# Masked cross-attention and a gated feed-forward block with table-decoded weights

A Trainium2 kernel in Tile, and a series of changes to it. Each change is traced through the code, then its result is given.

The kernel normalises `x` along `T`, projects queries, keys and values, and runs 64 units of four heads (`NU = 2 * NK`) through two passes of `scores`: the first finds each row's maximum, the second feeds `Exp` and `apply_v`. The tables `lumps` and `after` place the projections, DRAM round trips, denominators and residual adds at numbered steps, and `tc.manual_schedule()` keeps each engine's instructions in the order in which the code writes them. Tags in the pools share slots, and the dependencies between accesses to a tile supply the semaphores. Meanwhile VectorE decodes feed-forward weights from 16-entry table indices by bit masks and `copy_predicated`. The second part computes gate and up products, `Silu`, and the down product for eight blocks of 512 rows, and adds the residual from `x2_d`.

## The inputs

The reference program's inputs, by name, type and shape:

~~~text
x: float32 [16, 256, 512]
ctx_2048: float32 [16, 256, 512]
mask_Bx1x2048_fk1: float32 [16, 1, 512]
L0_xattn_Wq: float32 [256, 256]
L0_xattn_bq: float32 [256]
L0_xattn_Wk: float32 [256, 256]
L0_xattn_bk: float32 [256]
L0_xattn_Wv: float32 [256, 256]
L0_xattn_bv: float32 [256]
L0_ffn_lut: float32 [16]
L0_ffn_gate_idx: int32 [1376, 512]
L0_ffn_up_idx: int32 [1376, 512]
L0_ffn_down_idx: int32 [512, 1376]
~~~

## The kernel

This version passes the check below.

~~~python
from collections import defaultdict
from contextlib import ExitStack
import concourse.bass as bass
import concourse.tile as tile
from concourse import mybir
from concourse.masks import make_identity
from concourse._compat import with_exitstack
F32 = mybir.dt.float32
I32 = mybir.dt.int32
AF = mybir.ActivationFunctionType
ALU = mybir.AluOpType
AX = mybir.AxisListType
PSUM = bass.MemoryType.PSUM
DRAM = bass.MemoryType.DRAM
@with_exitstack
def kernel_body(
    ctx: ExitStack,
    tc: tile.TileContext,
    x: bass.AP,
    src: bass.AP,
    mask: bass.AP,
    wqT: bass.AP,
    bq: bass.AP,
    wkT: bass.AP,
    bk: bass.AP,
    wvT: bass.AP,
    bv: bass.AP,
    lut: bass.AP,
    gate_idxT: bass.AP,
    up_idxT: bass.AP,
    down_idxT: bass.AP,
    out: bass.AP,
):
    nc = tc.nc
    P = 128
    B, C, T = x.shape
    HEADS, D = 16, 16
    LUT = lut.shape[0]
    INTER = gate_idxT.shape[1]
    NEG = 1.0e6
    EPS = 1e-5
    QK = 0.25
    NCH = T // P
    NCC = C // P
    NK = B * NCC
    NU = 2 * NK
    NH = T // P
    NO = (INTER + P - 1) // P
    AHEAD = 7
    NSTEP = NCH * NU
    PIECE = INTER // 4
    ctx.enter_context(tc.manual_schedule())
    cpool = ctx.enter_context(tc.tile_pool(name="const", bufs=1))
    wpool = ctx.enter_context(tc.tile_pool(name="ffnw", bufs=1))
    rpool = ctx.enter_context(tc.tile_pool(name="res", bufs=2))
    xpool = ctx.enter_context(tc.tile_pool(name="xT", bufs=3))
    dpool = ctx.enter_context(tc.tile_pool(name="dram", bufs=1, space=DRAM))
    ps_a = ctx.enter_context(tc.tile_pool(name="ps_a", bufs=2, space=PSUM))
    ps_b = ctx.enter_context(tc.tile_pool(name="ps_b", bufs=4, space=PSUM))
    ident = cpool.tile([P, P], F32, tag="ident", name="ident")
    make_identity(nc, ident)
    eps = cpool.tile([P, 1], F32, tag="eps", name="eps")
    nc.vector.memset(eps, EPS)
    lut_b = cpool.tile([P, LUT], F32, tag="lut", name="lut_b")
    lut_x = cpool.tile([P, LUT // 2], I32, tag="lutx", name="lut_x")
    wg = wpool.tile([P, NH, INTER], F32, tag="wg", name="wg")
    wu = wpool.tile([P, NH, INTER], F32, tag="wu", name="wu")
    x2_d = [dpool.tile([P, T], F32, tag=f"x2_{k}", name=f"x2_{k}") for k in range(NK)]
    def row_stats(pool, mv, xt, name):
        st = pool.tile([P, 6], F32, tag="bn", name=f"bn_{name}")
        nc.vector.bn_stats(st, xt)
        nc.vector.bn_aggr(mv, st)
    def row_rstd(mv, rstd, nmr):
        nc.scalar.activation(rstd, mv[:, :, 1], AF.Sqrt, bias=eps)
        nc.vector.reciprocal(rstd, rstd)
        nc.vector.scalar_tensor_tensor(nmr, mv[:, :, 0], -1.0, rstd, ALU.mult, ALU.mult)
    lut_i = lut_b.bitcast(I32)
    def look_up(pool, dst, it, name):
        rows, n = it.shape
        v = nc.vector
        def new(tag):
            return pool.tile([P, n], I32, tag=tag, name=f"{tag}_{name}")[:rows]
        m, ops = [], []
        def low():
            m.append(new("b0"))
            v.tensor_scalar(m[0], it, 31, 31, ALU.logical_shift_left, ALU.arith_shift_right)
        def bit(i):
            m.append(new(f"b{i}"))
            v.tensor_scalar(m[i], it, 1 << i, None, ALU.bitwise_and)
        ops.append(low)
        for i in range(1, 4):
            ops.append(lambda i=i: bit(i))
        d = dst.bitcast(I32)
        got = {}
        def leaf(k, to):
            a, c = lut_x[:rows, k : k + 1], lut_i[:rows, 2 * k : 2 * k + 1]
            v.tensor_scalar(to, m[0], a, c, ALU.bitwise_and, ALU.bitwise_xor)
            got[k] = to
        def join(level, k, k2):
            v.copy_predicated(got[k], m[level], got[k2])
        ops.append(lambda: leaf(0, d))
        ops.append(lambda: leaf(1, new("ta")))
        ops.append(lambda: join(1, 0, 1))
        ops.append(lambda: leaf(2, new("tb")))
        ops.append(lambda: leaf(3, new("ta")))
        ops.append(lambda: join(1, 2, 3))
        ops.append(lambda: join(2, 0, 2))
        ops.append(lambda: leaf(4, new("tb")))
        ops.append(lambda: leaf(5, new("ta")))
        ops.append(lambda: join(1, 4, 5))
        ops.append(lambda: leaf(6, new("tc")))
        ops.append(lambda: leaf(7, new("ta")))
        ops.append(lambda: join(1, 6, 7))
        ops.append(lambda: join(2, 4, 6))
        ops.append(lambda: join(3, 0, 4))
        return ops
    xTs = {}
    def load_x2(pool, n, t):
        xt = pool.tile([P, T], F32, tag="x2", name=f"x2_{n}_{t}", bufs=4)
        nc.sync.dma_start(xt, x2_d[4 * n + t])
        return xt
    def prep_stats(pool, n):
        mv = pool.tile([P, 4, 2], F32, tag="mv", name=f"mv_{n}")
        rstd = pool.tile([P, 4], F32, tag="rs", name=f"rs_{n}")
        nmr = pool.tile([P, 4], F32, tag="nr", name=f"nr_{n}")
        xts = [load_x2(pool, n, t) for t in range(4)]
        for t in range(4):
            row_stats(pool, mv[:, t, :], xts[t], f"f{n}_{t}")
        row_rstd(mv, rstd, nmr)
        xTs[n] = xpool.tile([P, NH, 4 * P], F32, tag="xT", name=f"xT_{n}")
        xns = {}
        def norm(t):
            xns[t] = pool.tile([P, T], F32, tag="xn2", name=f"xn2_{n}_{t}", bufs=2)
            nc.vector.tensor_scalar(
                xns[t], xts[t], rstd[:, t : t + 1], nmr[:, t : t + 1], ALU.mult, ALU.add
            )
        def turn(t):
            pt = ps_b.tile([P, 512], F32, tag="b", name=f"pt_{n}_{t}")
            xn = xns.pop(t)
            for h in range(NH):
                nc.tensor.transpose(
                    pt[:, h * P : (h + 1) * P], xn[:, h * P : (h + 1) * P], ident
                )
            nc.scalar.copy(
                xTs[n][:, :, t * P : (t + 1) * P], pt.rearrange("p (h r) -> p h r", r=P)
            )
        return norm, turn
    with ExitStack() as att:
        ac = att.enter_context(tc.tile_pool(name="att_const", bufs=1))
        p1 = att.enter_context(tc.tile_pool(name="att1", bufs=1))
        p2 = att.enter_context(tc.tile_pool(name="att2", bufs=2))
        pp = att.enter_context(tc.tile_pool(name="att_p", bufs=3))
        lp = att.enter_context(tc.tile_pool(name="lookup", bufs=1))
        wq = ac.tile([P, NCC, C], F32, tag="wq", name="wq")
        wk = ac.tile([P, NCC, C], F32, tag="wk", name="wk")
        wv = ac.tile([P, NCC, C], F32, tag="wv", name="wv")
        bvb = ac.tile([P, C], F32, tag="bvb", name="bvb")
        rows = ac.tile([B * NCH + 2 * NCC, P], F32, tag="rows", name="rows")
        cols = ac.tile([P, B * NCH + 2 * NCC], F32, tag="cols", name="cols")
        bqc = cols[:, B * NCH : B * NCH + NCC]
        bkc = cols[:, B * NCH + NCC : B * NCH + 2 * NCC]
        mrows = ac.tile([P, T], F32, tag="mrows", name="mrows")
        mq16, mk16 = mrows[0:B], mrows[32 : 32 + B]
        zeros, ones = mrows[64:80], mrows[96:104]
        mcomp = ac.tile([P, B, 32], F32, tag="mcomp", name="mcomp")
        mv1 = ac.tile([P, NK, 2], F32, tag="mv1", name="mv1")
        rstd1 = ac.tile([P, NK], F32, tag="rstd1", name="rstd1")
        nmr1 = ac.tile([P, NK], F32, tag="nmr1", name="nmr1")
        qps = [ac.tile([P, T], F32, tag=f"qp{i}", name=f"qp{i}") for i in range(4)]
        kps = [ac.tile([P, T], F32, tag=f"kp{i}", name=f"kp{i}") for i in range(4)]
        vas = [ac.tile([P, NCH, HEADS, 32], F32, tag=f"va{i}", name=f"va{i}") for i in range(2)]
        qds = [dpool.tile([8, 32, T], F32, tag=f"qd{i}", name=f"qd{i}") for i in range(2)]
        kds = [dpool.tile([8, 32, T], F32, tag=f"kd{i}", name=f"kd{i}") for i in range(2)]
        def eight(row):
            return row.rearrange("p (o t) -> p o t", o=1).to_broadcast([1, 8, T])
        def stats1(b):
            for o in range(NCC):
                xs = rpool.tile([P, T], F32, tag="x2", name=f"xs_{b}_{o}", bufs=4)
                nc.sync.dma_start(xs, x[b, o * P : (o + 1) * P, :])
                row_stats(p2, mv1[:, b * NCC + o, :], xs, f"a{b}_{o}")
        def rstd1_of(lo, hi):
            at = slice(lo * NCC, hi * NCC)
            row_rstd(mv1[:, at, :], rstd1[:, at], nmr1[:, at])
        inp = {}
        def load_b(b):
            xn = p2.tile([P, NCC, T], F32, tag="xn", name=f"xn_{b}")
            nc.sync.dma_start(xn, x[b].rearrange("(o p) t -> p o t", p=P))
            cx = p2.tile([P, NCC, T], F32, tag="ctx", name=f"ctx_{b}")
            nc.sync.dma_start(cx, src[b].rearrange("(o p) t -> p o t", p=P))
            mb = p2.tile([P, T], F32, tag="mb", name=f"mb_{b}")
            nc.sync.dma_start(mb, mask[b, 0].partition_broadcast(P))
            inp[b] = (cx, xn, mb)
        def norm1(b, eng):
            xn = inp[b][1]
            for o in range(NCC):
                i = b * NCC + o
                eng.tensor_scalar(
                    xn[:, o, :], xn[:, o, :], rstd1[:, i : i + 1], nmr1[:, i : i + 1],
                    ALU.mult, ALU.add,
                )
        nc.gpsimd.memset(zeros, 0.0)
        nc.gpsimd.memset(ones, 1.0)
        nc.gpsimd.dma_start(
            rows[0 : B * NCH], mask.rearrange("b o (c p) -> (b o c) p", p=P)
        )
        for i, w in enumerate((bq, bk)):
            at = B * NCH + NCC * i
            nc.gpsimd.dma_start(rows[at : at + NCC], w.rearrange("(o p) -> o p", p=P))
        nc.gpsimd.dma_start(mq16, mask[:, 0, :])
        nc.gpsimd.dma_start(mk16, mask[:, 0, :])
        load_b(0)
        nc.sync.dma_start(wk, wkT.rearrange("(o p) n -> p o n", p=P))
        nc.sync.dma_start(wq, wqT.rearrange("(o p) n -> p o n", p=P))
        for i in range(2):
            for d in (qds[i], kds[i]):
                nc.sync.dma_start(
                    d[:, 16:32, :].rearrange("h r t -> r h t"),
                    zeros.rearrange("r (o t) -> r o t", o=1).to_broadcast([16, 8, T]),
                )
            nc.sync.dma_start(kds[i][:, 17, :], ones)
        nc.sync.dma_start(wv, wvT.rearrange("(o p) n -> p o n", p=P))
        nc.sync.dma_start(bvb, bv.partition_broadcast(P))
        nc.sync.dma_start(lut_b, lut.partition_broadcast(P))
        for t in vas:
            nc.gpsimd.memset(t, 1.0)
        for h in range(8):
            nc.gpsimd.dma_start(
                mcomp[16 * h : 16 * (h + 1)], mask[:, 0, :].rearrange("b (a f) -> a b f", f=32)
            )
        for o in range(NCC):
            row_stats(p2, mv1[:, o, :], inp[0][1][:, o, :], f"a0_{o}")
        rstd1_of(0, 1)
        norm1(0, nc.vector)
        nc.vector.tensor_scalar(mq16, mq16, NEG, None, ALU.mult)
        nc.vector.tensor_scalar(mk16, mk16, -1.0, None, ALU.add)
        pc = ps_b.tile([P, 512], F32, tag="b", name="pcols")
        n = B * NCH + 2 * NCC
        nc.tensor.transpose(pc[:, :n], rows, ident[:n, :n])
        nc.vector.tensor_copy(cols, pc[:, :n])
        nc.vector.tensor_scalar(bqc, bqc, QK, None, ALU.mult)
        def lut_diff():
            pairs = lut_i.rearrange("p (k two) -> p two k", two=2)
            nc.vector.tensor_tensor(lut_x, pairs[:, 0], pairs[:, 1], ALU.bitwise_xor)
        nat = {}
        def project(k, which):
            b, oc = divmod(k, NCC)
            cx, xn, mb = inp[b]
            w, src_t = (wk, cx) if which == "k" else (wq, xn)
            ps = ps_b.tile([P, 512], F32, tag="b", name=f"p{which}_{k}")
            for o in range(NCC):
                nc.tensor.matmul(
                    ps, w[:, o, oc * P : (oc + 1) * P], src_t[:, o, :],
                    start=(o == 0), stop=(o == NCC - 1),
                )
            t = p1.tile([P, T], F32, tag=f"nat{which}", name=f"nat{which}_{k}")
            if which == "k":
                nc.scalar.activation(t, ps, AF.Identity, bias=bkc[:, oc : oc + 1])
            else:
                nc.scalar.activation(t, ps, AF.Identity, bias=bqc[:, oc : oc + 1], scale=QK)
            nc.gpsimd.tensor_tensor(t, t, mb, ALU.mult)
            nat[which, k] = t
        def send(k, which):
            b = k // NCC
            d, m16 = (kds, mk16) if which == "k" else (qds, mq16)
            nc.sync.dma_start(d[k % 2][:, 16, :], eight(m16[b : b + 1]))
            nc.sync.dma_start(d[k % 2][:, 0:16, :], nat.pop((which, k)))
        def fetch(k, e):
            i = 2 * (k % 2) + e
            for d, tiles in ((kds, kps), (qds, qps)):
                nc.sync.dma_start(tiles[i], d[k % 2].rearrange("(j e) r t -> e j r t", e=2)[e])
        def project_v(k, i):
            b, half = divmod(k, 2)
            cx = inp[b][0]
            c = 2 * half + i
            ps = ps_b.tile([P, 512], F32, tag="b", name=f"pv_{b}_{c}")
            for o in range(NCC):
                nc.tensor.matmul(
                    ps[:, :C], cx[:, o, c * P : (c + 1) * P], wv[:, o, :],
                    start=(o == 0), stop=(o == NCC - 1),
                )
            vt = p2.tile([P, C], F32, tag="vt", name=f"vt_{b}_{c}")
            nc.scalar.copy(vt, ps[:, :C])
            nc.gpsimd.tensor_tensor(vt, vt, bvb, ALU.add)
            v4 = vt.rearrange("p (h e d) -> p e h d", e=2, d=D)
            a4 = vas[b % 2][:, c].rearrange("p (h e) d -> p e h d", e=2)
            m = cols[:, b * NCH + c : b * NCH + c + 1]
            for e in range(2):
                nc.gpsimd.tensor_scalar(
                    a4[:, e, :, 16 * e : 16 * e + 16], v4[:, e], m, None, ALU.mult
                )
        nms, pts, us = {}, {}, {}
        def scores(sa, sb):
            ua, ca = divmod(sa, NCH) if sa is not None else (None, None)
            ub, cb = divmod(sb, NCH) if sb is not None else (None, None)
            if ca == 0:
                nms[ua] = p2.tile([P, 4, NCH], F32, tag="nm", name=f"nm_{ua}")
            if sb is not None:
                pts[sb] = pp.tile([P, 4, T], F32, tag="pt", name=f"pt_{ub}_{cb}")
            pairs = []
            for half in range(2):
                pa = None
                pbs = {}
                if sa is not None:
                    pa = ps_a.tile([P, 2, 512], F32, tag="a", name=f"pa_{ua}_{ca}_{half}")
                for jj in range(2):
                    if sa is not None:
                        j = 2 * half + jj
                        at = slice(32 * j, 32 * j + 32)
                        nc.tensor.matmul(
                            pa[:, jj, :], qps[ua % 4][at, ca * P : (ca + 1) * P],
                            kps[ua % 4][at, :], start=True, stop=True,
                        )
                    if sb is not None:
                        j = 2 * (1 - half) + jj
                        at = slice(32 * j, 32 * j + 32)
                        pb = ps_b.tile([P, 512], F32, tag="b", name=f"pb_{ub}_{cb}_{j}")
                        nc.tensor.matmul(
                            pb, kps[ub % 4][at, cb * P : (cb + 1) * P],
                            qps[ub % 4][at, :], start=True, stop=True,
                        )
                        pbs[j] = pb
                pairs.append((half, pa, pbs))
            for half, pa, pbs in pairs:
                if pa is not None:
                    nc.vector.tensor_reduce(
                        nms[ua][:, 2 * half : 2 * half + 2, ca], pa, AX.X, ALU.max, negate=True
                    )
                for j, pb in pbs.items():
                    nc.scalar.activation(pts[sb][:, j, :], pb, AF.Exp)
        def turn_max(u):
            ps = ps_b.tile([P, 512], F32, tag="b", name=f"pmx_{u}")
            nm = nms.pop(u).rearrange("p j c -> p (j c)")
            nc.tensor.transpose(ps[: 4 * NCH, :P], nm, ident)
            mx = p2.tile([4 * NCH, P], F32, tag="mx", name=f"mx_{u}")
            nc.scalar.copy(mx, ps[: 4 * NCH, :P])
            nc.sync.dma_start(
                qps[u % 4][17 : P : 32, :].rearrange("j (c t) -> j c t", t=P), mx
            )
        def apply_v(u, half):
            k, e = divmod(u, 2)
            b, oc = divmod(k, NCC)
            ps = ps_b.tile([P, 512], F32, tag="b", name=f"pv_{u}_{half}")
            for i in range(2):
                c = 2 * half + i
                pt = pts.pop(NCH * u + c)
                for j in range(4):
                    nc.tensor.matmul(
                        ps[32 * j : 32 * j + 32, :], vas[b % 2][:, c, 8 * oc + 2 * j + e, :],
                        pt[:, j, :], start=(i == 0), stop=(i == 1),
                    )
            us[u, half] = rpool.tile([P, T], F32, tag=f"us{half}", name=f"us_{u}_{half}", bufs=3 - 2 * half)
            nc.scalar.copy(us[u, half], ps)
        dens, rbs = {}, {}
        def add_halves(u):
            a, b = us[u, 0], us.pop((u, 1))
            nc.gpsimd.tensor_tensor(a, a, b, ALU.add)
        def take_sums(k, e):
            if e == 0:
                dens[k] = p2.tile([P, 32], F32, tag="den", name=f"den_{k}")
            s = us[2 * k + e, 0][16 * (1 - e) : P : 32, :]
            nc.sync.dma_start(
                dens[k][64 * e : 64 * e + 64, :], s.rearrange("j (a f) -> j a f", f=32)
            )
        def merge(k):
            a, b = us[2 * k, 0], us.pop((2 * k + 1, 0))
            for j in range(4):
                at = slice(32 * j + 16, 32 * j + 32)
                nc.sync.dma_start(a[at, :], b[at, :])
        def invert(k):
            d = dens[k]
            nc.vector.reciprocal(d, d)
            nc.vector.tensor_tensor(d, d, mcomp[:, k // NCC, :], ALU.mult)
        def send_sums(k):
            d = dens.pop(k)
            rd = dpool.tile([8, T], F32, tag=f"rd{k % 2}", name=f"rd_{k}")
            for e in range(2):
                nc.sync.dma_start(
                    rd.rearrange("(j e) t -> e j t", e=2)[e], d[64 * e : 64 * e + 64, :]
                )
            rbs[k] = rd
        def spread_sums(k):
            rb = rpool.tile([P, T], F32, tag="rb", name=f"rb_{k}", bufs=1)
            nc.sync.dma_start(
                rb, rbs[k].rearrange("h (o t) -> h o t", o=1).to_broadcast([8, 16, T])
            )
            b, oc = divmod(k, NCC)
            xr = rpool.tile([P, T], F32, tag="xr", name=f"xr_{k}", bufs=1)
            nc.sync.dma_start(xr, x[b, oc * P : (oc + 1) * P, :])
            rbs[k] = (rb, xr)
        def finish_rows(k):
            rb, xr = rbs.pop(k)
            u = us.pop((2 * k, 0))
            nc.gpsimd.tensor_tensor(u, u, rb, ALU.mult)
            nc.gpsimd.tensor_tensor(u, u, xr, ALU.add)
            nc.sync.dma_start(x2_d[k], u)
        lumps, after = defaultdict(list), defaultdict(list)
        for u in range(NU):
            lumps[4 * u + 2].append(lambda u=u: apply_v(u, 0))
            lumps[4 * u + 4].append(lambda u=u: apply_v(u, 1))
            after[4 * u + 5].append(lambda u=u: add_halves(u))
        for k in range(NK):
            t = 8 * k
            lumps[t - 17].append(lambda k=k: project(k, "k"))
            lumps[t - 13].append(lambda k=k: project(k, "q"))
            lumps[t - 15].append(lambda k=k: project_v(k, 0))
            lumps[t - 11].append(lambda k=k: project_v(k, 1))
            lumps[t - 3].append(lambda k=k: turn_max(2 * k))
            lumps[t + 1].append(lambda k=k: turn_max(2 * k + 1))
            after[t - 15].append(lambda k=k: send(k, "k"))
            after[t - 12].append(lambda k=k: send(k, "q"))
            after[t - 10].append(lambda k=k: fetch(k, 0))
            after[t - 8].append(lambda k=k: fetch(k, 1))
            after[t + 6].append(lambda k=k: take_sums(k, 0))
            after[t + 10].append(lambda k=k: (take_sums(k, 1), merge(k)))
            after[t + 12].append(lambda k=k: invert(k))
            after[t + 13].append(lambda k=k: send_sums(k))
            after[t + 14].append(lambda k=k: spread_sums(k))
            after[t + 16].append(lambda k=k: finish_rows(k))
        for b in range(1, B):
            after[16 * b - 26].append(lambda b=b: load_b(b))
            after[16 * b - 19].append(lambda b=b: norm1(b, nc.gpsimd))
            after[-14 + b if b < 4 else 4 * (b - 4)].append(lambda b=b: stats1(b))
        for lo, hi in ((1, 4), (4, 10), (10, B)):
            s = -10 if lo == 1 else 4 * (hi - 4) - 3
            after[s].append(lambda lo=lo, hi=hi: rstd1_of(lo, hi))
        after[-10].append(lut_diff)
        pieces = [
            (w, idx, h, k)
            for k in range(4)
            for w, idx in ((wg, gate_idxT), (wu, up_idxT))
            for h in range(NH)
        ]
        EARLY = 24
        its = {}
        def load_piece(pool, i):
            w, idx, h, k = pieces[i]
            it = pool.tile([P, PIECE], I32, tag="idx", name=f"idx_{i}", bufs=2)
            nc.sync.dma_start(it, idx[h * P : (h + 1) * P, k * PIECE : (k + 1) * PIECE])
            its[i] = it
        def lookups(pool, lo, hi):
            load_piece(pool, lo)
            for i in range(lo, hi):
                w, idx, h, k = pieces[i]
                ops = look_up(pool, w[:, h, k * PIECE : (k + 1) * PIECE], its.pop(i), f"{i}")
                if i + 1 < hi:
                    load_piece(pool, i + 1)
                for op in ops:
                    op()
                    yield
        early = lookups(lp, 0, EARLY)
        blocks = {}
        for s in range(min(min(after), min(lumps)), NSTEP + 2):
            sa = s + AHEAD if 0 <= s + AHEAD < NSTEP else None
            sb = s if 0 <= s < NSTEP else None
            if sa is not None or sb is not None:
                scores(sa, sb)
            for fn in lumps.pop(s, ()):
                fn()
            for fn in after.pop(s, ()):
                fn()
            if s >= -AHEAD:
                for _ in range(2 if s % 8 else 1):
                    next(early, None)
            if s in (NSTEP - 17, NSTEP - 9):
                n = (s - NSTEP + 17) // 8
                blocks[n] = prep_stats(rpool, n)
            if s >= NSTEP - 16:
                n, t2 = divmod(s - NSTEP + 16, 8)
                if n < 2:
                    if t2 % 2 == 0:
                        blocks[n][0](t2 // 2)
                    else:
                        blocks[n][1](t2 // 2)
        for s in sorted(lumps):
            for fn in lumps[s]:
                fn()
        for s in sorted(after):
            for fn in after[s]:
                fn()
        for _ in early:
            pass
    with ExitStack() as ffn:
        wd_pool = ffn.enter_context(tc.tile_pool(name="wd", bufs=1))
        lp = ffn.enter_context(tc.tile_pool(name="lookup2", bufs=1))
        f1 = ffn.enter_context(tc.tile_pool(name="ffn1", bufs=1))
        wd = wd_pool.tile([P, NO, T], F32, tag="wd", name="wd")
        nblocks = NK // 4
        FIRST = 3
        def rows_of(o):
            return min(P, INTER - o * P)
        def lookups_d():
            for o in range(NO):
                rows = rows_of(o)
                it = lp.tile([P, T], I32, tag="idx", name=f"idx_d{o}", bufs=2)
                nc.sync.dma_start(it[:rows], down_idxT[o * P : o * P + rows, :])
                for op in look_up(lp, wd[:rows, o, :], it[:rows], f"d{o}"):
                    op()
                    yield
        hts = {n: [] for n in range(nblocks)}
        def gate_up(n, o):
            rows = rows_of(o)
            at = slice(o * P, o * P + rows)
            ps = ps_a.tile([P, 2, 512], F32, tag="a", name=f"pgu_{n}_{o}")
            for i, w in enumerate((wg, wu)):
                for h in range(NH):
                    nc.tensor.matmul(
                        ps[:rows, i, :], w[:, h, at], xTs[n][:, h, :],
                        start=(h == 0), stop=(h == NH - 1),
                    )
            sg = rpool.tile([P, 4 * P], F32, tag="us0", name=f"sg_{n}_{o}", bufs=3)
            nc.scalar.activation(sg[:rows], ps[:rows, 0, :], AF.Silu)
            ht = f1.tile([P, 4 * P], F32, tag="ht", name=f"ht_{n}_{o}", bufs=FIRST * NO + 2)
            nc.vector.tensor_tensor(ht[:rows], sg[:rows], ps[:rows, 1, :], ALU.mult)
            hts[n].append((ht, rows))
        def down(n):
            hs = hts.pop(n)
            xrs = []
            for t in range(4):
                xrs.append(f1.tile([P, T], F32, tag="xd", name=f"xd_{n}_{t}", bufs=2))
                nc.sync.dma_start(xrs[t], x2_d[4 * n + t])
                po = ps_b.tile([P, 512], F32, tag="b", name=f"po_{n}_{t}")
                for o, (ht, rows) in enumerate(hs):
                    nc.tensor.matmul(
                        po, ht[:rows, t * P : (t + 1) * P], wd[:rows, o, :],
                        start=(o == 0), stop=(o == NO - 1),
                    )
                ob = rpool.tile([P, T], F32, tag=("rb", "xr")[t % 2], name=f"ob_{n}_{t}", bufs=1)
                nc.vector.tensor_tensor(ob, po, xrs[t], ALU.add)
                b, o = divmod(4 * n + t, NCC)
                nc.sync.dma_start(out[b, o * P : (o + 1) * P, :], ob)
        def preparing(n):
            fn = {}
            def at(i):
                if n >= nblocks:
                    return
                if i == 0:
                    fn["norm"], fn["turn"] = prep_stats(rpool, n)
                elif 1 <= i <= 8:
                    fn["turn" if i % 2 == 0 else "norm"]((i - 1) // 2)
            return at
        late = lookups(lp, EARLY, len(pieces))
        late_d = lookups_d()
        def fill(n):
            for _ in range(n):
                if next(late, 1) == 1:
                    next(late_d, None)
        prep = preparing(2)
        for i in range(9):
            prep(i)
        for o in range(NO):
            for n in range(FIRST):
                gate_up(n, o)
                fill(11)
        for _ in late:
            pass
        for _ in late_d:
            pass
        for n in range(FIRST):
            xTs.pop(n)
        prep = preparing(FIRST)
        for n in range(FIRST):
            down(n)
            for i in range(3 * n, 3 * n + 3):
                prep(i)
        for n in range(FIRST, nblocks):
            prep = preparing(n + 1)
            for o in range(NO):
                gate_up(n, o)
                prep(o)
            xTs.pop(n)
            down(n)
_INS = [
    ("x", False),
    ("ctx_2048", False),
    ("mask_Bx1x2048_fk1", False),
    ("L0_xattn_Wq", True),
    ("L0_xattn_bq", False),
    ("L0_xattn_Wk", True),
    ("L0_xattn_bk", False),
    ("L0_xattn_Wv", True),
    ("L0_xattn_bv", False),
    ("L0_ffn_lut", False),
    ("L0_ffn_gate_idx", True),
    ("L0_ffn_up_idx", True),
    ("L0_ffn_down_idx", True),
]
_OUTS = [((16, 256, 512), "float32")]
def kernel(**inputs):
    import numpy as _np
    import concourse.bacc as _bacc
    import concourse.tile as _tile
    from concourse import mybir as _mybir
    from concourse.bass_utils import run_bass_kernel_spmd as _run
    nc = _bacc.Bacc("TRN2", target_bir_lowering=False, num_devices=1)
    arrays, args = {}, []
    for name, turned in _INS:
        a = _np.asarray(inputs[name])
        a = _np.ascontiguousarray(a.T if turned else a)
        arrays[f"in_{name}_dram"] = a
        args.append(
            nc.dram_tensor(
                f"in_{name}_dram", a.shape, _mybir.dt.from_np(a.dtype), kind="ExternalInput"
            ).ap()
        )
    for i, (shape, dtype) in enumerate(_OUTS):
        dt = _mybir.dt.from_np(_np.dtype(dtype))
        args.append(nc.dram_tensor(f"out_{i}_dram", shape, dt, kind="ExternalOutput").ap())
    with _tile.TileContext(nc) as tc:
        kernel_body(tc, *args)
    r = _run(nc, [arrays], core_ids=[0])
    return r.results[0]["out_0_dram"]
~~~

## The check

Each version is built for the chip and then run in the instruction-level simulator with its race detector on. The run must end, and the outputs must be finite and agree with the reference within bounds. A version can fail by a data race (a PSUM bank conflict among them), a semaphore race, a deadlock, NaN or inf, wrong values, a read of memory that it has not written, or a refusal by the build. The simulator fills memory that was never written with NaN and refuses most reads of bytes that still belong to an earlier tile. Tile gives a tile its slot at its first write; tiles of one tag take their slots in the order in which the code first writes them, while other ready work may be reordered; a deadlock over slots is found when the kernel is built.

## Change 1, to the kernel above

~~~diff
--- before.py
+++ after.py
@@ -507,7 +507,7 @@
                         ps[:rows, i, :], w[:, h, at], xTs[n][:, h, :],
                         start=(h == 0), stop=(h == NH - 1),
                     )
-            sg = rpool.tile([P, 4 * P], F32, tag="us0", name=f"sg_{n}_{o}", bufs=3)
+            sg = rpool.tile([P, 4 * P], F32, tag="us0", name=f"sg_{n}_{o}")
             nc.scalar.activation(sg[:rows], ps[:rows, 0, :], AF.Silu)
             ht = f1.tile([P, 4 * P], F32, tag="ht", name=f"ht_{n}_{o}", bufs=FIRST * NO + 2)
             nc.vector.tensor_tensor(ht[:rows], sg[:rows], ps[:rows, 1, :], ALU.mult)
@@ -516,7 +516,7 @@
             hs = hts.pop(n)
             xrs = []
             for t in range(4):
-                xrs.append(f1.tile([P, T], F32, tag="xd", name=f"xd_{n}_{t}", bufs=2))
+                xrs.append(f1.tile([P, T], F32, tag="xd", name=f"xd_{n}_{t}", bufs=3))
                 nc.sync.dma_start(xrs[t], x2_d[4 * n + t])
                 po = ps_b.tile([P, 512], F32, tag="b", name=f"po_{n}_{t}")
                 for o, (ht, rows) in enumerate(hs):
~~~

The change drops `bufs=3` from the `sg` tile in `gate_up`, leaving `rpool`'s default of 2 there, and raises `bufs` of the `xd` tiles in `down` from 2 to 3. Two things are to be checked: whether tag `us0` still has the slots that `apply_v` needs when its two callers name different counts, and whether a third `xd` slot in `f1` fits in SBUF.

All tiles of one tag in a pool share one set of slots, so every request for that tag has to name the same count. Tag `us0` of `rpool` has two callers. In `apply_v`, `half=0` makes `bufs=3 - 2 * half` equal 3, and all 64 units make that request before the feed-forward part begins. The changed `sg = rpool.tile([P, 4 * P], F32, tag="us0", name=f"sg_{n}_{o}")` names no count, so it takes the 2 of `tc.tile_pool(name="res", bufs=2)`. `gate_up(0, 0)` therefore asks for 2 slots of a tag that was declared with 3. The two counts contradict each other, and the build refuses that request.

The `xd` tiles have a single caller, so `bufs=3` is consistent there. The third slot of [128, 512] fp32 costs 2048 bytes per partition. Whether it fits is never reached: every `down(n)` is written after the loop that calls `gate_up` for the first `FIRST` blocks, and the build has stopped at the first call in that loop.

Verdict: the build refuses it.

Result: the version was refused by the build.

~~~text
AssertionError: In a pool, same tags must have the same bufs, align_bytes and offset, but bufs 2 != 3 or align_bytes 32 != 32 or offset None != None for us0
  line 609, in kernel: kernel_body(tc, *args)
  line 552, in kernel_body: gate_up(n, o)
  line 510, in gate_up: sg = rpool.tile([P, 4 * P], F32, tag="us0", name=f"sg_{n}_{o}")
~~~

## Change 2, to the kernel above

~~~diff
--- before.py
+++ after.py
@@ -348,7 +348,7 @@
                         ps[32 * j : 32 * j + 32, :], vas[b % 2][:, c, 8 * oc + 2 * j + e, :],
                         pt[:, j, :], start=(i == 0), stop=(i == 1),
                     )
-            us[u, half] = rpool.tile([P, T], F32, tag=f"us{half}", name=f"us_{u}_{half}", bufs=3 - 2 * half)
+            us[u, half] = rpool.tile([P, T], F32, tag=f"us{half}", name=f"us_{u}_{half}")
             nc.scalar.copy(us[u, half], ps)
         dens, rbs = {}, {}
         def add_halves(u):
@@ -524,7 +524,7 @@
                         po, ht[:rows, t * P : (t + 1) * P], wd[:rows, o, :],
                         start=(o == 0), stop=(o == NO - 1),
                     )
-                ob = rpool.tile([P, T], F32, tag=("rb", "xr")[t % 2], name=f"ob_{n}_{t}", bufs=1)
+                ob = rpool.tile([P, T], F32, tag="us1", name=f"ob_{n}_{t}")
                 nc.vector.tensor_tensor(ob, po, xrs[t], ALU.add)
                 b, o = divmod(4 * n + t, NCC)
                 nc.sync.dma_start(out[b, o * P : (o + 1) * P, :], ob)
~~~

The change leaves `us0` and `us1` in `apply_v` at `rpool`'s default `bufs`, and moves `ob` in `down` to tag `us1`. Two things are to be checked: whether tag `us0`, with `sg` still at `bufs=3`, holds `us[2k, 0]` until `finish_rows` beside the next two units' tiles, and whether each `ob` gets a `us1` slot only after that slot's earlier accesses end.

`apply_v` now requests `us0` and `us1` without a count and receives the 2 of `rpool`. `sg` in `gate_up` still requests `us0` with `bufs=3`. Tiles of one tag share one set of slots, so the tag has one count. The 64 calls of `apply_v(u, 0)` set it to 2, and `gate_up(0, 0)` then asks for 3. The build refuses that `rpool.tile` line.

A second fault lies behind it. `us[2k, 0]` starts at step 8k+2 and lives until `finish_rows(k)` at 8k+16, while `us[2k+2, 0]` starts at 8k+10 and `us[2k+3, 0]` at 8k+14. Three tiles then want two slots. Slots are handed out when the instructions are scheduled, after the whole body has been traced, so the conflicting count is met first.

For `us1`, `apply_v` and `ob` both take the default of 2, and the attention tiles of that tag end with `add_halves`. No `ob` is requested, because `down` follows the `gate_up` loop.

Verdict: the build refuses it.

Result: the version was refused by the build.

~~~text
AssertionError: In a pool, same tags must have the same bufs, align_bytes and offset, but bufs 3 != 2 or align_bytes 32 != 32 or offset None != None for us0
  line 609, in kernel: kernel_body(tc, *args)
  line 552, in kernel_body: gate_up(n, o)
  line 510, in gate_up: sg = rpool.tile([P, 4 * P], F32, tag="us0", name=f"sg_{n}_{o}", bufs=3)
~~~

## Change 3, to the kernel above

~~~diff
--- before.py
+++ after.py
@@ -348,7 +348,7 @@
                         ps[32 * j : 32 * j + 32, :], vas[b % 2][:, c, 8 * oc + 2 * j + e, :],
                         pt[:, j, :], start=(i == 0), stop=(i == 1),
                     )
-            us[u, half] = rpool.tile([P, T], F32, tag=f"us{half}", name=f"us_{u}_{half}", bufs=3 - 2 * half)
+            us[u, half] = rpool.tile([P, T], F32, tag=f"us{half}", name=f"us_{u}_{half}")
             nc.scalar.copy(us[u, half], ps)
         dens, rbs = {}, {}
         def add_halves(u):
@@ -507,7 +507,7 @@
                         ps[:rows, i, :], w[:, h, at], xTs[n][:, h, :],
                         start=(h == 0), stop=(h == NH - 1),
                     )
-            sg = rpool.tile([P, 4 * P], F32, tag="us0", name=f"sg_{n}_{o}", bufs=3)
+            sg = rpool.tile([P, 4 * P], F32, tag="us0", name=f"sg_{n}_{o}")
             nc.scalar.activation(sg[:rows], ps[:rows, 0, :], AF.Silu)
             ht = f1.tile([P, 4 * P], F32, tag="ht", name=f"ht_{n}_{o}", bufs=FIRST * NO + 2)
             nc.vector.tensor_tensor(ht[:rows], sg[:rows], ps[:rows, 1, :], ALU.mult)
@@ -524,7 +524,7 @@
                         po, ht[:rows, t * P : (t + 1) * P], wd[:rows, o, :],
                         start=(o == 0), stop=(o == NO - 1),
                     )
-                ob = rpool.tile([P, T], F32, tag=("rb", "xr")[t % 2], name=f"ob_{n}_{t}", bufs=1)
+                ob = rpool.tile([P, T], F32, tag="us1", name=f"ob_{n}_{t}")
                 nc.vector.tensor_tensor(ob, po, xrs[t], ALU.add)
                 b, o = divmod(4 * n + t, NCC)
                 nc.sync.dma_start(out[b, o * P : (o + 1) * P, :], ob)
~~~

The change leaves `us0` and `us1` in `apply_v`, and `sg` in `gate_up`, at `rpool`'s default of two buffers, and moves `ob` to tag `us1`. Two things are to be checked: whether two `us0` slots suffice while `us[2k, 0]` lives until `finish_rows` and `us[2k+1, 0]` until `merge`, and whether every `ob` in `down` can obtain a `us1` slot.

Tag `us0` has two slots. `apply_v(2, 0)`, at step 10, takes the slot of `us[1, 0]` once `merge(0)` has read it. `us[0, 0]` keeps the other until `finish_rows(0)` at step 16, and `us[2, 0]` lives until step 24. At step 14 the `nc.scalar.copy(us[u, half], ps)` of `apply_v(3, 0)` finds 2 of 2 slots held.

`tc.manual_schedule()` keeps written order, and the Trainium skill's PSUM page calls the ScalarE and GpSimd queues strict FIFO. Step 15's `Exp` instructions stand behind that copy. Its `ps` holds one of four `b` slots, the `pb` tiles for j = 2, 3, 0 hold the rest, and the matmul for j = 1 waits. Behind it waits `project(4, "k")`, whose `nc.gpsimd.tensor_tensor(t, t, mb, ALU.mult)` precedes `finish_rows(0)` on GpSimd. So `us[0, 0]` is never released, and the copy never starts.

For `us1` both callers take the default of 2, and each `ob` is stored before the second `ob` after it is written, so that place holds.

Verdict: it deadlocks.

Result: the version deadlocked.

~~~text
DeadlockException: Deadlock detected!
Tile us_3_0_1005 (needed by I-1006, InstTensorCopy from kernel.py::352) is waiting for a slot of tag 'us0' of pool 'res' (bufs=2); all of that tag's slots are held by us_0_0_524, us_2_0_840.
Tile pb_3_3_1_1032 (needed by I-1033, InstMatmult from kernel.py::317) is waiting for a slot of tag 'b' of pool 'ps_b' (bufs=4); all of that tag's slots are held by pb_3_3_0_1029, pb_3_3_2_1022, pb_3_3_3_1025, pv_3_0_996.
If the tiles on a line above must be live at the same time, raise bufs= for their tag or give some of them another tag.
  line 608, in kernel: with _tile.TileContext(nc) as tc:
~~~

## Change 4, to the kernel above

~~~diff
--- before.py
+++ after.py
@@ -329,13 +329,15 @@
                     nc.scalar.activation(pts[sb][:, j, :], pb, AF.Exp)
         def turn_max(u):
             ps = ps_b.tile([P, 512], F32, tag="b", name=f"pmx_{u}")
+            at = slice(C, C + P)
             nm = nms.pop(u).rearrange("p j c -> p (j c)")
-            nc.tensor.transpose(ps[: 4 * NCH, :P], nm, ident)
+            nc.tensor.transpose(ps[: 4 * NCH, at], nm, ident)
             mx = p2.tile([4 * NCH, P], F32, tag="mx", name=f"mx_{u}")
-            nc.scalar.copy(mx, ps[: 4 * NCH, :P])
-            nc.sync.dma_start(
+            nc.scalar.copy(mx, ps[: 4 * NCH, at])
+            nc.scalar.dma_start(
                 qps[u % 4][17 : P : 32, :].rearrange("j (c t) -> j c t", t=P), mx
             )
+            return ps
         def apply_v(u, half):
             k, e = divmod(u, 2)
             b, oc = divmod(k, NCC)
~~~

The change moves the transposed maxima in `turn_max` to columns `C` to `C + P` of `ps`, issues the `qps` write from `nc.scalar`, and returns `ps`. Two things are to be checked: whether the write to row 17 of each `qps` group stays ordered after `fetch` and the first-pass `scores` reads and before the second-pass reads, and whether the transpose and copy address the same columns within one bank.

`fetch` fills `qps[u % 4]`, and the first pass of unit u reads it at steps 4u-7 to 4u-4. Those matmuls feed the `tensor_reduce` calls that fill all 16 columns of `nm`. The transpose reads `nm`, the copy fills `mx`, and the DMA reads `mx`. This data chain places the row 17 write after the fetch and after every first-pass read, whichever engine issues it. `turn_max(u)` is written at step 4u-3, and the second pass reads the same rows from step 4u, so those matmuls depend on the DMA. The Trainium skill's DMA page makes the full completion semaphore the ordering, not the queue, and it lists ACT with SP as an engine for plain copies. For its data, the DMA on ScalarE waits only for the copy into `mx`, written just before it, and for `qps` accesses that this copy already follows, so no later access can block it.

With `C` = 256 and `P` = 128, `at` covers fp32 columns 256 to 383, bytes 1024 to 1535 of a 2048-byte bank. The transpose writes 16 partitions there and the copy reads exactly those. The lambdas in `lumps` drop the returned `ps`.

Verdict: it passes the check.

Result: the version passed the check.
